# A change to a kernel

A Trainium2 kernel in raw Bass. Each change is traced through the code before it is run; then its result is given, and at the end why.

## The inputs

From the reference program:

~~~python
kernel_name = 'mk_vit_tower_postln_d2_tok_img1024_r4_2d4e43'
~~~

The reference program's inputs, by name, type and shape:

~~~text
x: float32 [16, 256, 64, 2]
L0_tok_log_dt: float32 [256]
L0_tok_inv_A_real: float32 [256, 64]
L0_tok_A_imag: float32 [256, 64]
L0_tok_B_ri: float32 [256, 64, 2]
L0_attn_Wqkv: float32 [256, 768]
L0_attn_bqkv: float32 [768]
L0_attn_Wout: float32 [256, 256]
L0_attn_bout: float32 [256]
L0_ffn_Wq: float32 [16, 64, 256]
L0_ffn_Wk: float32 [16, 64, 256]
L0_ffn_Wv: float32 [8, 64, 256]
L0_ffn_Ws: float32 [16, 8, 256]
L0_ffn_Wd: float32 [16, 8, 256]
L0_ffn_Wo: float32 [8, 256, 64]
L1_attn_basis: float32 [256, 128]
L1_attn_q_coeffs: float32 [64, 128]
L1_attn_k_coeffs: float32 [64, 128]
L1_attn_v_coeffs: float32 [64, 128]
L1_attn_o_coeffs: float32 [64, 128]
L1_attn_decay_logit: float32 []
L1_attn_out_scale: float32 []
L1_ffn_wq: float32 [256, 256]
L1_ffn_wk: float32 [64, 256]
L1_ffn_wv: float32 [64, 256]
L1_ffn_wo: float32 [256, 256]
L1_ffn_q_gain: float32 [16]
L1_ffn_k_gain: float32 [4]
L1_ffn_fc_s1: float32 [8, 256, 64]
L1_ffn_fc_s2: float32 [8, 1024, 64]
L1_ffn_fc_mix: float32 [8, 1024, 256]
L1_ffn_fc_logits: float32 [8]
L1_ffn_pj_s1: float32 [8, 1024, 64]
L1_ffn_pj_s2: float32 [8, 256, 64]
L1_ffn_pj_mix: float32 [8, 256, 1024]
L1_ffn_pj_logits: float32 [8]
~~~

## The kernel

This version passes the check below. Parts that the changes do not touch are left out, as marked.

~~~python
import numpy as np
import concourse.bass as bass
from concourse import mybir
from contextlib import ExitStack
F32 = mybir.dt.float32
BF16 = mybir.dt.bfloat16
U32 = mybir.dt.uint32
I32 = mybir.dt.int32
ALU = mybir.AluOpType
ACT = mybir.ActivationFunctionType
AX = mybir.AxisListType
P = 128
NSEQ, T, D = 16, 256, 256
NT = T // P
ND = D // P
NST = 64
BL = 64
NA = D // BL
HC = 16
NCH = P // HC
H, DH, E = 16, 64, 8
HKV, HD = 4, 16
HID, BLK, BANK = 1024, 64, 8
LN_EPS, RMS_EPS = 1e-5, 1e-6
NEG = -1e30
N_LOADS, N_CONSTS = 22, 9
PER_DVE, PER_POOL = 33, 3
class Signal:
    def __init__(self, sem, per, before=0):
        self.sem, self.per, self.before, self.n = sem, per, before, 0
    def at(self, b, k):
        return b * self.per + (self.before + k)
def tower_kernel(nc, ins, consts, out):
    ctx = ExitStack()
    with ctx:
        def sb(name, shape, dt=F32):
            return ctx.enter_context(nc.sbuf_tensor(name, shape, dt))
        def sem(name):
            return ctx.enter_context(nc.semaphore(name))
        x0s = nc.dram_tensor("x0s", (NA, NSEQ, T, BL), F32, kind="Internal").ap()
        fc_blocks = nc.dram_tensor("fc_blocks", (2, 2, D // BLK, BLK, BLK), F32, kind="Internal").ap()
        pj_blocks = nc.dram_tensor("pj_blocks", (2, 2, HID // BLK, BLK, BLK), F32, kind="Internal").ap()
        fc_fold = nc.dram_tensor("fc_fold", (2, 2, D // BLK, BLK, HID), F32, kind="Internal").ap()
        pj_fold = nc.dram_tensor("pj_fold", (2, 2, HID // BLK, BLK, D), F32, kind="Internal").ap()
        w_qkv = sb("w_qkv", [P, ND, 3 * D])
        b_qkv = sb("b_qkv", [P, 3 * D])
        w_out = sb("w_out", [P, ND, D])
        b_out = sb("b_out", [P, D])
        wq_t = sb("wq_t", [P, ND, H * DH])
        wk_t = sb("wk_t", [P, ND, H * DH])
        wv_t = sb("wv_t", [P, ND, E * DH])
        wg_t = sb("wg_t", [P, ND, 2 * H * E])
        wo_t = sb("wo_t", [P, E * DH // P, D])
        basis_t = sb("basis_t", [P, D])
        coef_t = sb("coef_t", [P, 4 * 64])
        w_lin = sb("w_lin", [P, ND, 192])
        ow_t = sb("ow_t", [64, D])
        w_gqa = sb("w_gqa", [P, ND, 384])
        wo_gqa = sb("wo_gqa", [P, ND, D])
        w_fc = sb("w_fc", [P, ND, HID])
        w_pj = sb("w_pj", [P, HID // P, D])
        ident = sb("ident", [P, P])
        ident_bf = sb("ident_bf", [P, P], BF16)
        causal_bf = sb("causal_bf", [P, 512], BF16)
        rank = sb("rank", [P, E])
        rope_c = sb("rope_c", [P, NT, 8])
        rope_s = sb("rope_s", [P, NT, 8])
        rope_ns = sb("rope_ns", [P, NT, 8])
        decay_w = sb("decay_w", [P, 384])
        gains = sb("gains", [P, H + HKV])
        minus_half = sb("minus_half", [P, 64])
        oscale = sb("oscale", [P, 1])
        small = sb("small", [P, 64])
        ones_row = sb("ones_row", [1, P])
        ARENA = 34000
        arena = sb("arena", [P, ARENA])
        class Places:
            def __init__(self):
                self.at = 0
            def take(self, *shape, parts=P):
                n = int(np.prod(shape))
                ap = arena[0:parts, self.at:self.at + n]
                self.at += n
                assert self.at <= ARENA, self.at
                if len(shape) == 2:
                    ap = ap.rearrange("p (a b) -> p a b", a=shape[0])
                if len(shape) == 3:
                    ap = ap.rearrange("p (a b c) -> p a b c", a=shape[0], b=shape[1])
                if len(shape) == 4:
                    ap = ap.rearrange("p (a b c d) -> p a b c d", a=shape[0], b=shape[1], c=shape[2])
                return ap
        setup = Places()
        raw_wq = setup.take(8, 256)
        raw_wk = setup.take(8, 256)
        raw_wv = setup.take(4, 256)
        raw_wg = setup.take(2, 256)
        raw_wo = setup.take(2, 512)
        raw_gqa = setup.take(3, 256)
        raw_wog = setup.take(2, 256)
        raw_basis = setup.take(2, 128)
        raw_coef = setup.take(2, 128)
        raw_x = setup.take(NSEQ, 2, NST * 2)
        end_raw = setup.at
        lin_mask = setup.take(384)
        par_t = setup.take(4, P)
        fold = Places()
        mix_raw = fold.take(2048)
        second = mix_raw
        s2_raw = fold.take(8, 64)
        s1_raw = fold.take(8, 64)
        s1_t = fold.take(1024, parts=64)
        u_t = fold.take(4096, parts=64)
        folded = fold.take(4096, parts=64)
        assert fold.at <= end_raw, (fold.at, end_raw)
        c_t = setup.take(2, NSEQ, P)
        pw = setup.take(10, 2, P)
        par = setup.take(12, P)
        q_tab = [setup.take(2, HC, BL) for _ in range(2)]
        w_tab = [setup.take(2, HC, NA, NSEQ) for _ in range(2)]
        tmp = setup.take(4, 512)
        tok = [setup.take(HC, BL) for _ in range(2)]
        b_ri = par[:, 3:5, :].rearrange("p a b -> p (a b)").rearrange("p (m r) -> p r m", r=2)
        par_out = [par[:, 9, :], par[:, 10, :], b_ri[:, 0, :], b_ri[:, 1, :]]
        idx_tab = sb("idx_tab", [1, 32], U32)
        idx_f = sb("idx_f", [1, 16])
        idx_g = sb("idx_g", [1, 8])
        loop = Places()
        x_in = loop.take(NT, D)
        h_t = loop.take(ND, T)
        qkv = loop.take(NT, 3 * D)
        kv_prod = loop.take(NT, D)
        qn_t = loop.take(ND, T)
        w_out_kv = loop.take(ND, D)
        x_bias = loop.take(NT, D)
        y = loop.take(NT, D)
        h1 = loop.take(NT, D)
        h2 = loop.take(NT, D)
        h3 = loop.take(NT, D)
        x2 = loop.take(NT, D)
        h_out = loop.take(NT, D)
        gates = loop.take(NT, 2 * H, E)
        gate_a = loop.take(NT * 2 * H, E)
        gate_b = loop.take(NT * 2 * H, E)
        largest = sb("largest", [P, NT * 2 * H])
        picked = loop.take(NT, 2 * H, E)
        gates_f = gates.rearrange("p t h e -> p (t h) e")
        picked_f = picked.rearrange("p t h e -> p (t h) e")
        esig = loop.take(NT, H, E)
        mix = loop.take(NT, H, E)
        maskd = loop.take(NT, H, E)
        v_exp = loop.take(NT, E * DH)
        qk_t = loop.take(8, 2, T)
        v_h = loop.take(NT, H * DH)
        prod = loop.take(8192)
        act_junk = arena[:, loop.at:loop.at + 4 * D].rearrange("p (a b) -> p a b", a=4)
        probs = [loop.take(NT, T) for _ in range(2)]
        probs_t = [loop.take(512) for _ in range(2)]
        att = loop.take(NT, H * DH)
        y_e = loop.take(NT, E * DH)
        negmax = sb("negmax", [P, 2, 2])
        sums = sb("sums", [P, NT, H])
        rinv = sb("rinv", [P, NT, H])
        stats = sb("stats", [P, NT, 6])
        mv = sb("mv", [P, NT, 2])
        rstd = sb("rstd", [P, NT])
        ve = sb("ve", [P, NT])
        ssq = sb("ssq", [P, NT, 2])
        rqk = sb("rqk", [P, NT, 2])
        junk = sb("junk", [P, 1])
        y_e_t = prod[:, 0:1024].rearrange("p (a b) -> p a b", a=4)
        qk_lin = qk_t[0:64, 0, :, :]
        v_lin = v_h[:, 0, 0:128].rearrange("p (a b) -> p a b", a=NT)
        d_lin = v_h[:, 0, 128:512]
        r_lin = v_h[0:64, 1, 0:256]
        qkv_g = qkv[:, :, 0:384]
        sq_g = prod[:, 1024:1664].rearrange("p (a b) -> p a b", a=NT)
        qn = prod[:, 2048:2688].rearrange("p (a b) -> p a b", a=NT)
        rot = prod[:, 3072:3712].rearrange("p (a b) -> p a b", a=NT)
        rot2 = prod[:, 4096:4736].rearrange("p (a b) -> p a b", a=NT)
        qk_pad = sb("qk_pad", [P, NT, 5, 4, 32])
        ssg = sb("ssg", [P, NT, H + HKV])
        rg = sb("rg", [P, NT, H + HKV])
        qk_gt = qk_t[:, 0:3, :, :].rearrange("p a b c -> p (a b c)")[:, 0:1280].rearrange("p (a b) -> p a b", a=5)
        att_g = att[:, 0, 0:512].rearrange("p (a b) -> p a b", a=NT)
        att_n = att[:, 0, 512:1024].rearrange("p (a b) -> p a b", a=NT)
        att_t = att[:, 1, 0:512].rearrange("p (a b) -> p a b", a=ND)
        relu = att[:, 1, 512:1024].rearrange("p (a b) -> p a b", a=2)
        hid = prod[:, 0:2048].rearrange("p (a b) -> p a b", a=8)
        banks = [ctx.enter_context(nc.psum_tensor(f"bank{i}", [P, 512], F32)) for i in range(8)]
        S_BANKS, T_BANKS, V_BANK, D_BANK, G_BANKS = banks[0:2], banks[2:4], banks[4], banks[5], banks[6:8]
        cst_in = sem("cst_in")
        par_in = sem("par_in")
        x_raw_in = sem("x_raw_in")
        w_in = sem("w_in")
        logits_in = sem("logits_in")
        dve_setup = sem("dve_setup")
        act_setup = sem("act_setup")
        pool_setup = sem("pool_setup")
        turn_full = sem("turn_full")
        turn_done = sem("turn_done")
        idx_ready = sem("idx_ready")
        coef_ready = sem("coef_ready")
        coef_sum = sem("coef_sum")
        roll_out = sem("roll_out")
        fold_in = sem("fold_in")
        fold_out = sem("fold_out")
        member_in = sem("member_in")
        folded_done = sem("folded_done")
        powers_ready = sem("powers_ready")
        tables_ready = sem("tables_ready")
        tok_full = sem("tok_full")
        tok_done = sem("tok_done")
        tok_out = [sem("tok_out0"), sem("tok_out1")]
        setup_done = sem("setup_done")
        dconst = sem("dconst")
        dve_par = sem("dve_par")
        dve_small = sem("dve_small")
        sig = {}
        def signal(name, per, before=0):
            sig[name] = Signal(sem(name), per, before)
            return sig[name]
        dve_step = signal("dve_step", PER_DVE)
        pool_step = signal("pool_step", PER_POOL)
        g_full = signal("g_full", 32)
        g_done = signal("g_done", 32, before=2)
        d_full = signal("d_full", 11)
        d_done = signal("d_done", 11, before=1)
        s_full = signal("s_full", 32)
        s_max = signal("s_max", 32)
        s_exp = signal("s_exp", 32, before=2)
        t_full = signal("t_full", 32)
        t_done = signal("t_done", 32, before=2)
        v_full = signal("v_full", 5)
        v_done = signal("v_done", 5, before=1)
        x_loaded = sem("x_loaded")
        x_in_free = sem("x_in_free")
        out_ready = signal("out_ready", 1)
        out_stored = sem("out_stored")
        squares = signal("squares", 1)
        qk_norm = signal("qk_norm", 1)
        kv_ready = signal("kv_ready", 1)
        bias_added = signal("bias_added", 1)
        h_ready = signal("h_ready", 3)
        var_ready = signal("var_ready", 4)
        rstd_ready = signal("rstd_ready", 4)
        gate_exp = signal("gate_exp", 1)
        vh_ready = signal("vh_ready", 1)
        ye_ready = signal("ye_ready", 1)
        msq = signal("msq", 2)
        ms_ready = signal("ms_ready", 2)
        rms_ready = signal("rms_ready", 2)
        xn_ready = signal("xn_ready", 2)
        sq_ready = signal("sq_ready", 1)
        ssg_ready = signal("ssg_ready", 1)
        rg_ready = signal("rg_ready", 1)
        qn_ready = signal("qn_ready", 1)
        rot_ready = signal("rot_ready", 1)
        attn_ready = signal("attn_ready", 1)
        relu_ready = signal("relu_ready", 4)
        hid_ready = signal("hid_ready", 4)
        block = ctx.enter_context(nc.Block())
        TURNS = []
        def weight_turns(raw, rows, cols, dst, scale=1.0):
            tiles = [raw[:, r, c * P:(c + 1) * P] for c in range(cols) for r in range(rows)]
            for n in range(0, len(tiles), 4):
                part = tiles[n:n + 4]
                TURNS.append((part, dst[:, n * P:(n + len(part)) * P], scale))
        flat = lambda t: t[:].rearrange("p a b -> p (a b)")
        PAR_TURNS = 1
        for c in range(0, NSEQ, 2):
            tiles = [raw_x[:, cc, :, :].rearrange("p g (n r) -> p r (g n)", r=2)[:, ri] for cc in (c, c + 1) for ri in (0, 1)]
            TURNS.append((tiles, c_t[:, :, c:c + 2, :].rearrange("p r c h -> p c r h"), 1.0))
        X_TURNS = len(TURNS)
        weight_turns(raw_wq, 8, 2, flat(wq_t), DH ** -0.5)
        weight_turns(raw_wk, 8, 2, flat(wk_t))
        weight_turns(raw_wv, 4, 2, flat(wv_t))
        weight_turns(raw_wg, 2, 2, flat(wg_t))
        weight_turns(raw_wo, 2, 4, flat(wo_t))
        weight_turns(raw_gqa, 3, 2, flat(w_gqa))
        weight_turns(raw_wog, 2, 2, flat(wo_gqa))
        weight_turns(raw_basis, 2, 1, basis_t[:])
        weight_turns(raw_coef, 2, 1, coef_t[:])
        N_TURNS = PAR_TURNS + len(TURNS)
        BANKS = [("fc", D // BLK, HID // BLK), ("pj", HID // BLK, D // BLK)]
        fold_turns_end = []
        for _, n_in, n_out in BANKS:
            for _ in range(2):
                turns = -(-n_in // 8) + 8 + n_in * n_out * BLK // 512
                fold_turns_end.append((fold_turns_end or [N_TURNS + 3])[-1] + turns)
        @block.sync
        def _(sp):
            sp.dma_start(ident[:], consts["c_ident"]).then_inc(cst_in, 16)
            with nc.allow_non_contiguous_dma(reason="256 values"):
                sp.dma_start(par[:, 0, 0:2], ins["L0_tok_log_dt"].rearrange("(g p) -> p g", p=P)).then_inc(par_in, 16)
            sp.dma_start(par[:, 1, :].rearrange("p (g n) -> p g n", g=2),
                         ins["L0_tok_inv_A_real"].rearrange("(g p) n -> p g n", p=P)).then_inc(par_in, 16)
            sp.dma_start(par[:, 2, :].rearrange("p (g n) -> p g n", g=2),
                         ins["L0_tok_A_imag"].rearrange("(g p) n -> p g n", p=P)).then_inc(par_in, 16)
            sp.dma_start(par[:, 3:5, :].rearrange("p a b -> p (a b)").rearrange("p (g n) -> p g n", g=2),
                         ins["L0_tok_B_ri"].rearrange("(g p) n r -> p g (n r)", p=P)).then_inc(par_in, 16)
            sp.dma_start(small[0:1, 0:8], ins["L1_ffn_fc_logits"].rearrange("(a n) -> a n", a=1)).then_inc(logits_in, 16)
            sp.dma_start(small[0:1, 8:16], ins["L1_ffn_pj_logits"].rearrange("(a n) -> a n", a=1)).then_inc(logits_in, 16)
            for g in range(2):
                sp.dma_start(raw_x[:, :, g, :], ins["x"][:, g * P:(g + 1) * P].rearrange("c p n r -> p c (n r)")).then_inc(x_raw_in, 16)
            cl = [(causal_bf[:], consts["c_causal"]), (rank[:], consts["c_rank"]),
                  (rope_c[:], consts["c_rope_c"]), (rope_s[:], consts["c_rope_s"]), (rope_ns[:], consts["c_rope_ns"]),
                  (decay_w[:], consts["c_decay"]),
                  (oscale[:], ins["L1_attn_out_scale"].rearrange("(a n) -> a n", a=1).to_broadcast([P, 1])),
                  (small[:, 40:41], ins["L1_attn_decay_logit"].rearrange("(a n) -> a n", a=1).to_broadcast([P, 1])),
                  (lin_mask, consts["c_causal_lin"])]
            assert len(cl) == N_CONSTS
            for dst, src in cl:
                sp.dma_start(dst, src).then_inc(dconst, 16)
            loads = [
                (raw_wq[:], ins["L0_ffn_Wq"].rearrange("h d c -> (h d) c").rearrange("(r p) c -> p r c", p=P)),
                (raw_wk[:], ins["L0_ffn_Wk"].rearrange("h d c -> (h d) c").rearrange("(r p) c -> p r c", p=P)),
                (raw_wv[:], ins["L0_ffn_Wv"].rearrange("h d c -> (h d) c").rearrange("(r p) c -> p r c", p=P)),
                (raw_wg[:, 0, :], ins["L0_ffn_Ws"].rearrange("h e c -> (h e) c")),
                (raw_wg[:, 1, :], ins["L0_ffn_Wd"].rearrange("h e c -> (h e) c")),
                (raw_gqa[:, 0:2, :], ins["L1_ffn_wq"].rearrange("(r p) c -> p r c", p=P)),
                (raw_gqa[0:64, 2, :], ins["L1_ffn_wk"]),
                (raw_gqa[64:128, 2, :], ins["L1_ffn_wv"]),
                (raw_wog[:], ins["L1_ffn_wo"].rearrange("(r p) c -> p r c", p=P)),
                (raw_basis[:], ins["L1_attn_basis"].rearrange("(r p) c -> p r c", p=P)),
                (raw_coef[0:64, 0, :], ins["L1_attn_q_coeffs"]),
                (raw_coef[64:128, 0, :], ins["L1_attn_k_coeffs"]),
                (raw_coef[0:64, 1, :], ins["L1_attn_v_coeffs"]),
                (raw_coef[64:128, 1, :], ins["L1_attn_o_coeffs"]),
                (w_qkv[:], ins["L0_attn_Wqkv"].rearrange("(t p) e -> p t e", p=P)),
                (w_out[:], ins["L0_attn_Wout"].rearrange("(t p) e -> p t e", p=P)),
                (b_qkv[:], ins["L0_attn_bqkv"].rearrange("(a n) -> a n", a=1).to_broadcast([P, 3 * D])),
                (b_out[:], ins["L0_attn_bout"].rearrange("(a n) -> a n", a=1).to_broadcast([P, D])),
                (gains[:, 0:H], ins["L1_ffn_q_gain"].rearrange("(a n) -> a n", a=1).to_broadcast([P, H])),
                (gains[:, H:H + HKV], ins["L1_ffn_k_gain"].rearrange("(a n) -> a n", a=1).to_broadcast([P, HKV])),
            ] + [(raw_wo[:, f, :].rearrange("p (e d) -> p e d", e=E),
                  ins["L0_ffn_Wo"][:, f * P:(f + 1) * P, :].rearrange("e p d -> p e d")) for f in range(2)]
            assert len(loads) == N_LOADS
            for dst, src in loads:
                sp.dma_start(dst, src).then_inc(w_in, 16)
            sp.wait_ge(idx_ready, 1)
            nth = 0
            n_roll = 0
            for bank, (name, n_in, n_out_blocks) in enumerate(BANKS):
                s1, s2, mixw = (ins[f"L1_ffn_{name}_{x}"] for x in ("s1", "s2", "mix"))
                blocks, foldd = (fc_blocks, fc_fold) if bank == 0 else (pj_blocks, pj_fold)
                for k in range(2):
                    idx = sp.value_load(idx_tab[0:1, 8 * bank + k:8 * bank + k + 1], min_val=0, max_val=BANK - 1)
                    shift = sp.value_load(idx_tab[0:1, 16 + 8 * bank + k:17 + 8 * bank + k], min_val=0, max_val=n_in - 1)
                    for copy in range(2):
                        sp.dma_start(blocks[k, copy], s1[idx].rearrange("(g c) d -> g c d", g=n_in)).then_inc(roll_out, 16)
                        n_roll += 16
                    if nth == 0:
                        sp.wait_ge(turn_done, N_TURNS)
                    else:
                        sp.wait_ge(fold_out, 32 * nth)
                        sp.wait_ge(turn_done, fold_turns_end[nth - 1])
                    ob = n_out_blocks * BLK // P
                    sp.dma_start(mix_raw.rearrange("p (r c) -> p r c", r=ob), mixw[idx].rearrange("(r p) c -> p r c", p=P)).then_inc(fold_in, 16)
                    sp.dma_start(s2_raw[:, 0:ob, :], s2[idx].rearrange("(r p) c -> p r c", p=P)).then_inc(fold_in, 16)
                    sp.wait_ge(roll_out, n_roll)
                    run = blocks[k].rearrange("u g c d -> (u g c) d")
                    sp.dma_start(s1_raw[:, 0:n_in // 2, :],
                                 run[bass.ds((n_in - shift) * BLK, n_in * BLK), :].rearrange("(g p) d -> p g d", p=P)).then_inc(fold_in, 16)
                    sp.wait_ge(turn_done, fold_turns_end[nth])
                    for copy in range(2):
                        sp.dma_start(foldd[k, copy].rearrange("g c o -> c g o"),
                                     folded.rearrange("p (g o) -> p g o", g=n_in)).then_inc(fold_out, 16)
                    nth += 1
                    sp.wait_ge(fold_out, 32 * nth)
                    run = foldd[k].rearrange("u g c o -> (u g c) o")
# ... lines 371 to 380 left out
            def load_x(b):
                for t in range(NT):
                    sp.dma_start(x_in[:, t, :].rearrange("p (a l) -> p a l", a=NA),
                                 x0s[:, b, t * P:(t + 1) * P, :].rearrange("a p l -> p a l")).then_inc(x_loaded, 16)
            def store(b):
                sp.wait_ge(out_ready.sem, out_ready.at(b, 1))
                sp.dma_start(out[b].rearrange("(t p) d -> p t d", p=P), h_out[:]).then_inc(out_stored, 16)
# ... lines 388 to 399 left out
        def _(pe):
            def transpose(o, i):
                k = i.shape[0]
                return pe.transpose(o, i, ident[0:k, 0:k])
# ... lines 404 to 406 left out
            def next_turn():
                n = turn[0]
                if n >= 4:
                    pe.wait_ge(turn_done, n - 3)
                turn[0] += 1
                return G4[n % 4]
# ... lines 413 to 491 left out
            with pe.Fori(0, NSEQ) as b:
                ring = {"g": 0, "d": 0}
                def g_bank():
                    pe.wait_ge(g_done.sem, g_done.at(b, ring["g"] - 1))
                    ring["g"] += 1
                    return G_BANKS[(ring["g"] - 1) % 2]
                def g_used(k=0):
                    pe.wait_ge(g_done.sem, g_done.at(b, ring["g"] - k))
                def d_bank():
                    pe.wait_ge(d_done.sem, d_done.at(b, ring["d"]))
                    ring["d"] += 1
                    return D_BANK
                def transpose_tokens(src):
                    bank = g_bank()
                    for dt in range(ND):
                        for t in range(NT):
                            last = transpose(bank[:, dt * T + t * P:dt * T + (t + 1) * P], src[:, t, dt * P:(dt + 1) * P])
                    last.then_inc(g_full.sem, 1)
                    g_used()
                def product(o, lhs, rhs, n):
                    for i in range(n):
                        last = pe.matmul(o, lhs(i), rhs(i), start=(i == 0), stop=(i == n - 1))
                    return last
# ... lines 515 to 554 left out
                def scores(n):
# ... lines 556 to 562 left out
                    else:
                        g, s = divmod(n - H, 4)
                        rows = slice(32 * s, 32 * s + HD)
                        pe.matmul(bank[:], ident_bf[:], causal_bf[:], start=True, stop=False, skip_group_check=True)
                        pe.matmul(bank[:, 0:P], qk_gt[rows, g, 0:P], qk_gt[rows, 4, 0:P], start=False, stop=True,
                                  skip_group_check=True)
# ... lines 569 to 571 left out
                def turn_probs(n):
                    pe.wait_ge(s_exp.sem, s_exp.at(b, n + 1))
                    pe.wait_ge(t_done.sem, t_done.at(b, n - 1))
                    bank = T_BANKS[n % 2]
                    at = 0
                    for j in range(NT):
                        for i in range(NT):
                            if n >= H and j > i:
                                continue
                            last = transpose(bank[:, at:at + P], probs[n % 2][:, i, j * P:(j + 1) * P])
                            at += P
                    last.then_inc(t_full.sem, 1)
# ... lines 584 to 606 left out
                def attention(first):
                    for n in range(first, first + H + 2):
                        if n < first + H:
                            scores(n)
                        if first < n <= first + H:
                            turn_probs(n - 1)
                        if n >= first + 2:
                            if n == 2:
                                pe.wait_ge(vh_ready.sem, vh_ready.at(b, 1))
                            weigh(n - 2)
# ... lines 617 to 663 left out
                for g0 in range(0, 5, 2):
# ... lines 665 to 667 left out
                    for g in range(g0, min(g0 + 2, 5)):
                        for t in range(NT):
                            last = transpose(bank[:, (g - g0) * T + t * P:(g - g0) * T + (t + 1) * P],
                                             qk_pad[:, t, g, :, :].rearrange("p s d -> p (s d)"))
                    last.then_inc(g_full.sem, 1)
                g_used()
# ... lines 674 to 695 left out
        def _(act):
# ... lines 697 to 700 left out
            act.activation(small[0:1, 18:20], small[0:1, 16:18], ACT.Exp).then_inc(act_setup, 1)
            act.wait_ge(dconst, 16 * N_CONSTS)
            act.activation(small[:, 41:42], small[:, 40:41], ACT.Exp, scale=-1.0).then_inc(act_setup, 1)
            act.wait_ge(dve_small, 2)
# ... lines 705 to 708 left out
            def bank_of_turn():
                act.wait_ge(turn_full, turn[0] + 1)
                turn[0] += 1
                return banks[4 + (turn[0] - 1) % 4]
# ... lines 713 to 773 left out
                def g_bank():
                    act.wait_ge(g_full.sem, g_full.at(b, n_g[0] + 1))
                    n_g[0] += 1
                    return G_BANKS[(n_g[0] - 1) % 2]
                def copy_turned(dst):
                    bank = g_bank()
                    act.activation(dst, bank[:].rearrange("p (a b) -> p a b", a=2), ACT.Copy).then_inc(g_done.sem, 1)
# ... lines 781 to 800 left out
                def exps(n):
                    act.wait_ge(s_max.sem, s_max.at(b, n + 1))
                    if n >= 2:
                        act.wait_ge(t_full.sem, t_full.at(b, n - 1))
                    head = n if n < H else 4 * ((n - H) % 4) + (n - H) // 4
                    for t in range(NT):
                        w = T if n < H else P * (t + 1)
                        last = act.activation(probs[n % 2][:, t, 0:w], S_BANKS[n % 2][:, t * T:t * T + w], ACT.Exp,
                                              bias=negmax[:, n % 2, t:t + 1], accum_out=sums[:, t, head:head + 1])
                    last.then_inc(s_exp.sem, 1)
                def probs_copy(n):
                    act.wait_ge(t_full.sem, t_full.at(b, n + 1))
                    w = 512 if n < H else 384
                    act.activation(probs_t[n % 2][:, 0:w], T_BANKS[n % 2][:, 0:w], ACT.Copy).then_inc(t_done.sem, 1)
                def attention(first):
                    for n in range(first, first + H + 2):
                        if n < first + H:
                            exps(n)
                        if first < n <= first + H:
                            probs_copy(n - 1)
                        if first == 0 and n >= 6 and (n - 2) % 4 == 0:
                            part_copy((n - 2) // 4 - 1)
                def part_copy(c):
                    act.wait_ge(v_full.sem, v_full.at(b, c + 1))
                    act.activation(att[:, :, 256 * c:256 * c + 256], V_BANK[:].rearrange("p (t d) -> p t d", t=NT),
                                   ACT.Copy).then_inc(v_done.sem, 1)
# ... lines 827 to 839 left out
                def mean_squares(src, k):
                    for t in range(NT):
                        last = act.activation(act_junk[:, t, :], src[:, t, :], ACT.Square, accum_out=ssq[:, t, 0:1])
                    last.then_inc(msq.sem, 1)
# ... lines 844 to 871 left out
        def _(dve):
            steps = [0]
            def link(ins):
                steps[0] += 1
                ins.then_inc(dve_setup, 1)
                dve.wait_ge(dve_setup, steps[0])
# ... lines 878 to 885 left out
            dve.tensor_tensor(two(u), two(ar), dtb, ALU.mult)
            link(dve.tensor_tensor(two(w), two(ai), dtb, ALU.mult))
            dve.tensor_scalar(t1, u, -0.5, None, ALU.mult)
            link(dve.tensor_scalar(t2, w, 0.5, None, ALU.mult))
            dve.tensor_scalar(u, t1, -1.0, 1.0, ALU.mult, ALU.add)
            link(dve.tensor_tensor(w, t2, t2, ALU.mult))
            link(dve.tensor_tensor(den, u, u, ALU.mult))
            link(dve.tensor_tensor(den, den, w, ALU.add))
            dve.tensor_tensor(ar, t1, t1, ALU.mult)
            link(dve.reciprocal(u, den))
            link(dve.tensor_tensor(ar, ar, w, ALU.add))
            link(dve.tensor_scalar(ar, ar, -1.0, 1.0, ALU.mult, ALU.add))
            link(dve.tensor_scalar(t2, t2, -2.0, None, ALU.mult))
            dve.tensor_tensor(t1, ar, u, ALU.mult)
            dve.tensor_tensor(t2, t2, u, ALU.mult).then_inc(dve_par, 1)
            dve.wait_ge(logits_in, 32)
            for k in range(2):
                link(dve.max(small[0:1, 48 + 8 * k:56 + 8 * k], small[0:1, 8 * k:8 * k + 8]))
                link(dve.max_index(idx_tab[0:1, 8 * k:8 * k + 8], small[0:1, 48 + 8 * k:56 + 8 * k], small[0:1, 8 * k:8 * k + 8]))
            link(dve.tensor_copy(idx_f[:], idx_tab[0:1, 0:16]))
            link(dve.tensor_scalar(idx_g[:], idx_f[:, 0:8], 4.0, -4.0, ALU.is_ge, ALU.mult))
            link(dve.tensor_tensor(idx_f[:, 0:8], idx_f[:, 0:8], idx_g[:], ALU.add))
            dve.tensor_copy(idx_tab[0:1, 16:32], idx_f[:]).then_inc(idx_ready, 1)
            top = small[0:1, 48:64].rearrange("p (k n) -> p k n", k=2)
            dve.tensor_tensor(small[0:1, 16:18], top[:, :, 1], top[:, :, 0], ALU.subtract).then_inc(dve_small, 1)
            dve.wait_ge(act_setup, 3)
            link(dve.tensor_scalar(small[0:1, 20:22], small[0:1, 18:20], 1.0, None, ALU.add))
            link(dve.reciprocal(small[0:1, 22:24], small[0:1, 20:22]))
            co = small[0:1, 24:28].rearrange("p (k n) -> p k n", k=2)
            dve.tensor_copy(co[:, :, 0], small[0:1, 22:24])
            dve.tensor_tensor(co[:, :, 1], small[0:1, 18:20], small[0:1, 22:24], ALU.mult).then_inc(coef_ready, 1)
            dve.wait_ge(act_setup, 4)
            dve.tensor_scalar(small[:, 42:43], small[:, 41:42], 1.0, 1.8e19, ALU.add, ALU.min).then_inc(dve_small, 1)
            dve.wait_ge(act_setup, 5)
            dve.tensor_scalar(small[:, 44:45], small[:, 43:44], -1.0, None, ALU.mult).then_inc(dve_small, 1)
            dve.wait_ge(turn_done, 1)
            dve.tensor_copy(pw[:, 0, 0, :], par_t[:, 0, :])
            link(dve.tensor_copy(pw[:, 0, 1, :], par_t[:, 1, :]))
            for k in range(7):
                re, im = pw[:, k, 0, :], pw[:, k, 1, :]
                dve.tensor_tensor(tmp[:, 0, 0:P], re, re, ALU.mult)
                dve.tensor_tensor(tmp[:, 1, 0:P], im, im, ALU.mult)
                link(dve.scalar_tensor_tensor(out=pw[:, k + 1, 1, :], in0=re, scalar=2.0, in1=im, op0=ALU.mult, op1=ALU.mult))
                link(dve.tensor_tensor(pw[:, k + 1, 0, :], tmp[:, 0, 0:P], tmp[:, 1, 0:P], ALU.subtract))
            link(dve.tensor_scalar(pw[:, 6:8, 1, :], pw[:, 6:8, 1, :], -1.0, None, ALU.mult))
            link(dve.tensor_scalar(pw[:, 9, :, :], par_t[:, 2:4, :], 2.0, None, ALU.mult))
            def cmul(o_re, o_im, a, bb, n, shape):
                t = [tmp[:, i, 0:n].rearrange("p (x y) -> p x y", x=shape[0]) for i in range(4)]
                dve.tensor_tensor(t[0], a[0], bb[0], ALU.mult)
                dve.tensor_tensor(t[1], a[1], bb[1], ALU.mult)
                dve.tensor_tensor(t[2], a[0], bb[1], ALU.mult)
                link(dve.tensor_tensor(t[3], a[1], bb[0], ALU.mult))
                dve.tensor_tensor(o_re, t[0], t[1], ALU.subtract)
                return dve.tensor_tensor(o_im, t[2], t[3], ALU.add)
            dve.wait_ge(turn_done, PAR_TURNS + X_TURNS)
            for ch in range(NCH):
                hs = slice(ch * HC, (ch + 1) * HC)
                q, wt = q_tab[ch % 2], w_tab[ch % 2]
                if ch >= 2:
                    dve.wait_ge(tok_full, 2 * (ch - 1))
                if ch < 2:
                    dve.memset(q[:, 0, :, 0:1], 1.0)
                    dve.memset(q[:, 1, :, 0:1], 0.0)
                dve.tensor_copy(q[:, 0, :, 1:2], pw[:, 0, 0, hs].unsqueeze(2))
                link(dve.tensor_copy(q[:, 1, :, 1:2], pw[:, 0, 1, hs].unsqueeze(2)))
                for k in range(1, 6):
                    n = 1 << k
                    pk = [pw[:, k, i, hs].unsqueeze(2).to_broadcast([P, HC, n]) for i in range(2)]
                    link(cmul(q[:, 0, :, n:2 * n], q[:, 1, :, n:2 * n], [q[:, i, :, 0:n] for i in range(2)], pk, HC * n, (HC, n)))
                bb = [pw[:, 9, i, hs].unsqueeze(2).to_broadcast([P, HC, NSEQ]) for i in range(2)]
                cc = [c_t[:, i, :, hs].rearrange("p c h -> p h c") for i in range(2)]
                link(cmul(wt[:, 0, :, 0, :], wt[:, 1, :, 0, :], cc, bb, HC * NSEQ, (HC, NSEQ)))
                for k, a in ((6, 1), (7, 2)):
                    m = NSEQ * a
                    flat_w = [wt[:, i, :, :, :].rearrange("p h a c -> p h (a c)") for i in range(2)]
                    pk = [pw[:, k, i, hs].unsqueeze(2).to_broadcast([P, HC, m]) for i in range(2)]
                    last = cmul(flat_w[0][:, :, m:2 * m], flat_w[1][:, :, m:2 * m], [f[:, :, 0:m] for f in flat_w], pk,
                                HC * m, (HC, m))
                    if a == 1:
                        link(last)
                last.then_inc(tables_ready, 1)
            dve.wait_ge(act_setup, 6)
            link(dve.tensor_tensor(decay_w[:], decay_w[:], lin_mask, ALU.mult))
            dve.wait_ge(w_in, 16 * N_LOADS)
            link(dve.tensor_scalar(gains[:, 0:H], gains[:, 0:H], HD ** -0.5, None, ALU.mult))
            dve.tensor_copy(ident_bf[:], ident[:])
            link(dve.memset(qk_pad[:].rearrange("p a b c d -> p (a b c d)"), 0.0))
            dve.wait_ge(folded_done, 2)
            dve.sem_inc(d_done.sem, 1)
            dve.sem_inc(setup_done, 1)
            dve.wait_ge(setup_done, 4)
            with dve.Fori(0, NSEQ) as b:
                n_step, n_d = [0], [0]
                def step(ins):
                    n_step[0] += 1
                    ins.then_inc(dve_step.sem, 1)
                    dve.wait_ge(dve_step.sem, dve_step.at(b, n_step[0]))
                def d_bank():
                    dve.wait_ge(d_full.sem, d_full.at(b, n_d[0] + 1))
                    n_d[0] += 1
                    return D_BANK
                def layer_norm(src, dst, k, done, n):
                    for t in range(NT):
                        last = dve.bn_stats(stats[:, t, :], src[:, t, :])
                    step(last)
                    dve.memset(junk[:], 0.0)
                    for t in range(NT):
                        last = dve.bn_aggr(mv[:, t, :], stats[:, t, :])
                    step(last)
                    dve.tensor_scalar(ve[:], mv[:, :, 1], LN_EPS, None, ALU.add).then_inc(var_ready.sem, 1)
                    dve.wait_ge(rstd_ready.sem, rstd_ready.at(b, k))
                    for t in range(NT):
                        last = dve.tensor_scalar(dst[:, t, :], src[:, t, :], mv[:, t, 0:1], rstd[:, t:t + 1],
                                                 ALU.subtract, ALU.mult)
                    last.then_inc(done.sem, 1)
                    dve.wait_ge(done.sem, done.at(b, n))
                for t in range(NT):
                    for half in range(2):
                        bank = d_bank()
                        cols = slice(384 * half, 384 * half + 384)
                        dve.tensor_tensor(qkv[:, t, cols], bank[:, 0:384], b_qkv[:, cols], ALU.add).then_inc(d_done.sem, 1)
                dve.wait_ge(d_done.sem, d_done.at(b, 4))
                dve.tensor_tensor(kv_prod[:], qkv[:, :, D:2 * D], qkv[:, :, 2 * D:3 * D], ALU.mult).then_inc(kv_ready.sem, 1)
                bank = d_bank()
                for dt in range(ND):
                    last = dve.tensor_scalar(w_out_kv[:, dt, :], w_out[:, dt, :], bank[:, dt:dt + 1], None, ALU.mult)
                last.then_inc(d_done.sem, 1)
                dve.wait_ge(bias_added.sem, bias_added.at(b, 1))
                bank = d_bank()
                for t in range(NT):
                    last = dve.scalar_tensor_tensor(out=y[:, t, :], in0=bank[:, t * D:(t + 1) * D], scalar=rqk[:, t, 0:1],
                                                    in1=x_bias[:, t, :], op0=ALU.mult, op1=ALU.add)
                last.then_inc(d_done.sem, 1)
                dve.wait_ge(d_done.sem, d_done.at(b, 6))
                layer_norm(y, h1, 1, h_ready, 1)
                dve.wait_ge(g_done.sem, g_done.at(b, 4))
                step(dve.tensor_scalar(esig[:], esig[:], 1.0, None, ALU.add))
                step(dve.reciprocal(esig[:], esig[:]))
                def top(src, dst):
                    shape = [P, NT * 2 * H, E]
                    step(dve.tensor_reduce(largest[:], src, AX.X, ALU.max))
                    step(dve.tensor_tensor(gate_a, src, largest[:].unsqueeze(2).to_broadcast(shape), ALU.is_equal))
                    step(dve.tensor_tensor(gate_a, gate_a, rank[:].unsqueeze(1).to_broadcast(shape), ALU.mult))
                    step(dve.tensor_reduce(largest[:], gate_a, AX.X, ALU.max))
                    step(dve.tensor_tensor(dst, gate_a, largest[:].unsqueeze(2).to_broadcast(shape), ALU.is_equal))
                top(gates_f, gate_b)
                step(dve.scalar_tensor_tensor(out=gates_f, in0=gate_b, scalar=NEG, in1=gates_f, op0=ALU.mult, op1=ALU.add))
                top(gates_f, picked_f)
                step(dve.tensor_tensor(picked_f, picked_f, gate_b, ALU.add))
                step(dve.tensor_tensor(mix[:], esig[:], picked[:, :, 0:H, :], ALU.mult))
                dve.wait_ge(g_done.sem, g_done.at(b, 6))
                pr = prod.rearrange("p (h e d) -> p h e d", h=H, e=E)
# ... lines 1038 to 1045 left out
                def maxima(n):
                    dve.wait_ge(s_full.sem, s_full.at(b, n + 1))
                    if n >= 2:
                        dve.wait_ge(s_exp.sem, s_exp.at(b, n - 1))
                    dve.tensor_reduce(negmax[:, n % 2, :], S_BANKS[n % 2][:].rearrange("p (t j) -> p t j", t=NT), AX.X, ALU.max,
                                      negate=True).then_inc(s_max.sem, 1)
# ... lines 1052 to 1064 left out
                def add_residual(res, dst, k):
                    bank = d_bank()
                    dve.tensor_tensor(dst[:], bank[:].rearrange("p (t d) -> p t d", t=NT), res[:], ALU.add).then_inc(d_done.sem, 1)
                    dve.wait_ge(d_done.sem, d_done.at(b, k))
# ... lines 1069 to 1074 left out
                def rms_scale(src, k):
                    dve.wait_ge(msq.sem, msq.at(b, k))
                    dve.tensor_scalar(ve[:], ssq[:, :, 0], 1.0 / D, RMS_EPS, ALU.mult, ALU.add).then_inc(ms_ready.sem, 1)
                    dve.wait_ge(rms_ready.sem, rms_ready.at(b, k))
                    for t in range(NT):
                        last = dve.tensor_scalar(y[:, t, :], src[:, t, :], rstd[:, t:t + 1], None, ALU.mult)
                    last.then_inc(xn_ready.sem, 1)
# ... lines 1082 to 1093 left out
                dve.tensor_tensor(att_n.rearrange("p t (h d) -> p t h d", d=HD), att_g.rearrange("p t (h d) -> p t h d", d=HD),
                                  rinv[:].unsqueeze(3).to_broadcast([P, NT, H, HD]), ALU.mult).then_inc(attn_ready.sem, 1)
                add_residual(h3, x2, 10)
                rms_scale(x2, 2)
                add_residual(x2, y, 11)
                dve.wait_ge(out_stored, b * 16 + 16)
                layer_norm(y, h_out, 4, out_ready, 1)
                assert n_d[0] == 11 and n_step[0] == dve_step.per, (n_d, n_step)
        @block.gpsimd
        def _(pool):
            for bank in range(2):
                pool.wait_ge(member_in, 32 * (bank + 1))
                dst = (w_fc, w_pj)[bank][:].rearrange("p a b -> p (a b)")
                pool.tensor_tensor(dst, dst, second, ALU.add).then_inc(folded_done, 1)
            pool.wait_ge(folded_done, 2)
            pool.sem_inc(setup_done, 2)
            pool.wait_ge(setup_done, 4)
            with pool.Fori(0, NSEQ) as b:
                n_step = [0]
                def step(ins):
                    n_step[0] += 1
                    ins.then_inc(pool_step.sem, 1)
                    pool.wait_ge(pool_step.sem, pool_step.at(b, n_step[0]))
                def inverse_root(dst, src, n, done):
                    pool.tensor_tensor(dst, src, minus_half[:, 0:n], ALU.pow).then_inc(done.sem, 1)
                pool.wait_ge(x_loaded, b * 32 + 32)
                pool.tensor_tensor(x_bias[:], x_in[:], b_out[:].unsqueeze(1).to_broadcast([P, NT, D]),
                                   ALU.add).then_inc(bias_added.sem, 1)
                pool.wait_ge(squares.sem, squares.at(b, 1))
                inverse_root(rqk[:].rearrange("p a b -> p (a b)"), ssq[:].rearrange("p a b -> p (a b)"), 4, qk_norm)
                pool.wait_ge(var_ready.sem, var_ready.at(b, 1))
                inverse_root(rstd[:], ve[:], 2, rstd_ready)
                pool.wait_ge(var_ready.sem, var_ready.at(b, 2))
                inverse_root(rstd[:], ve[:], 2, rstd_ready)
                pool.wait_ge(var_ready.sem, var_ready.at(b, 3))
                inverse_root(rstd[:], ve[:], 2, rstd_ready)
                pool.wait_ge(ms_ready.sem, ms_ready.at(b, 1))
                inverse_root(rstd[:], ve[:], 2, rms_ready)
                pool.wait_ge(ssg_ready.sem, ssg_ready.at(b, 1))
                step(pool.tensor_tensor(rg[:].rearrange("p a b -> p (a b)"), ssg[:].rearrange("p a b -> p (a b)"),
                                        minus_half[:, 0:40], ALU.pow))
                pool.tensor_tensor(rg[:], rg[:], gains[:].unsqueeze(1).to_broadcast([P, NT, H + HKV]), ALU.mult).then_inc(rg_ready.sem, 1)
                pool.wait_ge(qn_ready.sem, qn_ready.at(b, 1))
                NH = H + HKV
                for t in range(NT):
                    hd = lambda a: a[:, t, :].rearrange("p (h z d) -> p h z d", h=NH, z=2)
                    wide = [P, NH, 8]
                    cs, sn, ns = (r[:, t, :].unsqueeze(1).to_broadcast(wide) for r in (rope_c, rope_s, rope_ns))
                    src, a, c = hd(qn), hd(rot), hd(rot2)
                    pool.tensor_tensor(a[:, :, 0, :], src[:, :, 0, :], cs, ALU.mult)
                    pool.tensor_tensor(a[:, :, 1, :], src[:, :, 1, :], cs, ALU.mult)
                    pool.tensor_tensor(c[:, :, 0, :], src[:, :, 1, :], sn, ALU.mult)
                    step(pool.tensor_tensor(c[:, :, 1, :], src[:, :, 0, :], ns, ALU.mult))
                    q4 = lambda x: x[:, t, 0:256].rearrange("p (s g d) -> p s g d", s=4, g=4)
                    for s in range(4):
                        pool.tensor_tensor(qk_pad[:, t, 0:4, s, 0:HD], q4(rot)[:, s], q4(rot2)[:, s], ALU.add)
                    k4 = lambda x: x[:, t, 256:320].rearrange("p (s d) -> p s d", s=4)
                    last = pool.tensor_tensor(qk_pad[:, t, 4, :, 0:HD], k4(rot), k4(rot2), ALU.add)
                last.then_inc(rot_ready.sem, 1)
                pool.wait_ge(ms_ready.sem, ms_ready.at(b, 2))
                inverse_root(rstd[:], ve[:], 2, rms_ready)
                pool.wait_ge(var_ready.sem, var_ready.at(b, 4))
                inverse_root(rstd[:], ve[:], 2, rstd_ready)
                assert n_step[0] == pool_step.per, n_step
def constants():
    import ml_dtypes
    i = np.arange(P)
    causal = np.zeros((P, 4, P), np.float32)
    causal[:, 0] = causal[:, 3] = np.where(i[None, :] > i[:, None], NEG, 0.0)
    causal[:, 1] = NEG
    pos = np.arange(T, dtype=np.float32)
    inv = (1.0 / np.float32(10000.0) ** (np.arange(0, HD, 2, dtype=np.float32) / np.float32(HD))).astype(np.float32)
    angle = (pos[:, None] * inv[None, :]).astype(np.float32).astype(np.float64)
    turned = lambda a: np.ascontiguousarray(a.astype(np.float32).reshape(NT, P, 8).transpose(1, 0, 2))
    gap = np.concatenate([i[:, None] - i[None, :], i[:, None] + P - np.arange(T)[None, :]], axis=1)
    return {
        "c_ident": np.eye(P, dtype=np.float32),
        "c_causal": causal.reshape(P, 4 * P).astype(ml_dtypes.bfloat16),
        "c_rank": np.tile(np.arange(E, 0, -1, dtype=np.float32), (P, 1)),
        "c_rope_c": turned(np.cos(angle)),
        "c_rope_s": turned(np.sin(angle)),
        "c_rope_ns": turned(-np.sin(angle)),
        "c_decay": np.maximum(gap - 1, 0).astype(np.float32),
        "c_causal_lin": (gap > 0).astype(np.float32),
    }
def kernel(**inputs):
    import concourse.bacc as bacc
    from concourse.bass_utils import run_bass_kernel_spmd as run
    nc = bacc.Bacc("TRN2", target_bir_lowering=False, num_devices=1)
    arrays, ins, consts = {}, {}, {}
    for table, given in ((ins, inputs), (consts, constants())):
        for name, a in given.items():
            a = np.ascontiguousarray(a)
            a = a.reshape(a.shape or (1,))
            arrays[name] = a
            table[name] = nc.dram_tensor(name, a.shape, mybir.dt.from_np(a.dtype), kind="ExternalInput").ap()
    out = nc.dram_tensor("out", (NSEQ, T, D), F32, kind="ExternalOutput").ap()
    tower_kernel(nc, ins, consts, out)
    r = run(nc, [arrays], core_ids=[0])
    return r.results[0]["out"]
~~~

## The check

Each version is built for the chip and then run in the instruction-level simulator with its race detector on. The run must end, and the outputs must be finite and agree with the reference within bounds. A version can fail by a data race, a semaphore race, a deadlock, NaN or inf, wrong values, a read of memory that it has not written, or a refusal by the build. The simulator fills memory that was never written with NaN and refuses most reads of bytes that still belong to an earlier tile.

## Change 1, to the kernel above

~~~diff
--- before.py
+++ after.py
@@ -178,6 +178,7 @@
         rot = prod[:, 3072:3712].rearrange("p (a b) -> p a b", a=NT)
         rot2 = prod[:, 4096:4736].rearrange("p (a b) -> p a b", a=NT)
         qk_pad = sb("qk_pad", [P, NT, 5, 4, 32])
+        causal_f = qk_pad[:].rearrange("p a b c d -> p (a b c d)")[:, 0:512]
         ssg = sb("ssg", [P, NT, H + HKV])
         rg = sb("rg", [P, NT, H + HKV])
         qk_gt = qk_t[:, 0:3, :, :].rearrange("p a b c -> p (a b c)")[:, 0:1280].rearrange("p (a b) -> p a b", a=5)
@@ -302,7 +303,7 @@
             sp.dma_start(small[0:1, 8:16], ins["L1_ffn_pj_logits"].rearrange("(a n) -> a n", a=1)).then_inc(logits_in, 16)
             for g in range(2):
                 sp.dma_start(raw_x[:, :, g, :], ins["x"][:, g * P:(g + 1) * P].rearrange("c p n r -> p c (n r)")).then_inc(x_raw_in, 16)
-            cl = [(causal_bf[:], consts["c_causal"]), (rank[:], consts["c_rank"]),
+            cl = [(causal_f, consts["c_causal"]), (rank[:], consts["c_rank"]),
                   (rope_c[:], consts["c_rope_c"]), (rope_s[:], consts["c_rope_s"]), (rope_ns[:], consts["c_rope_ns"]),
                   (decay_w[:], consts["c_decay"]),
                   (oscale[:], ins["L1_attn_out_scale"].rearrange("(a n) -> a n", a=1).to_broadcast([P, 1])),
@@ -969,6 +970,8 @@
             dve.wait_ge(w_in, 16 * N_LOADS)
             link(dve.tensor_scalar(gains[:, 0:H], gains[:, 0:H], HD ** -0.5, None, ALU.mult))
             dve.tensor_copy(ident_bf[:], ident[:])
+            dve.wait_ge(dconst, 16 * N_CONSTS)
+            link(dve.tensor_copy(causal_bf[:], causal_f))
             link(dve.memset(qk_pad[:].rearrange("p a b c d -> p (a b c d)"), 0.0))
             dve.wait_ge(folded_done, 2)
             dve.sem_inc(d_done.sem, 1)
@@ -1156,7 +1159,6 @@
                 inverse_root(rstd[:], ve[:], 2, rstd_ready)
                 assert n_step[0] == pool_step.per, n_step
 def constants():
-    import ml_dtypes
     i = np.arange(P)
     causal = np.zeros((P, 4, P), np.float32)
     causal[:, 0] = causal[:, 3] = np.where(i[None, :] > i[:, None], NEG, 0.0)
@@ -1168,7 +1170,7 @@
     gap = np.concatenate([i[:, None] - i[None, :], i[:, None] + P - np.arange(T)[None, :]], axis=1)
     return {
         "c_ident": np.eye(P, dtype=np.float32),
-        "c_causal": causal.reshape(P, 4 * P).astype(ml_dtypes.bfloat16),
+        "c_causal": causal.reshape(P, 4 * P),
         "c_rank": np.tile(np.arange(E, 0, -1, dtype=np.float32), (P, 1)),
         "c_rope_c": turned(np.cos(angle)),
         "c_rope_s": turned(np.sin(angle)),
~~~

### Trace

1. The diff, in its order.
   - `causal_f` is a new name: the first 512 fp32 columns of `qk_pad`, flattened to 2·5·4·32 = 1280 columns.
   - In `cl`, the destination of `c_causal` changes from `causal_bf` to `causal_f`, still counted on `dconst`.
   - On DVE two statements are inserted: a wait `dconst >= 16 * N_CONSTS`, and a linked `tensor_copy(causal_bf[:], causal_f)` before the memset of `qk_pad`.
   - In `constants`, the `ml_dtypes` import goes and `c_causal` becomes fp32.

2. Shapes and dtypes. `qk_pad` has no dtype argument, so it is F32. The rearrange is the one the memset already uses, and the slice 0:512 lies inside 1280. Dim 0 steps one row and the later dim stays inside the row. `consts["c_causal"]` is (128, 512) float32 and its DRAM tensor takes its dtype from the array. The sync DMA is therefore fp32 to fp32. The Trainium skill's DMA page ties a cast to the GpSimd queue; no cast happens here, as the conversion is on DVE. Legal.

3. Is `ml_dtypes` needed elsewhere in `constants`? The function is printed whole, and its only use was the `.astype` on `c_causal`. No name is left dangling.

4. Who writes `causal_f` before the copy reads it? The list `cl` has 9 entries, matching `N_CONSTS`; each DMA adds 16, for a total of 144. The new wait asks for 16·9 = 144, the full sum, so an early partial count from a sibling DMA cannot satisfy it. The DMA page warns that intermediate values prove nothing about landed bytes; 144 is not intermediate. All 512 columns read by the copy are written by that one DMA.

5. Can that wait hang? SP issues the `cl` loop before `sp.wait_ge(idx_ready, 1)`, with no wait in front of it. ACT also waits on `dconst` at the same value ahead of its `act_setup` increments, and DVE had already waited for `act_setup` 6. Nothing printed decrements `dconst`. The wait is met without help from DVE.

6. Does the memset overwrite `causal_f` too soon? The inserted line is `link(dve.tensor_copy(causal_bf[:], causal_f))`, and `link` increments `dve_setup` and waits for `steps[0]`. The memset is issued only after the copy has completed, closing the write-after-read hazard. The memset against the DMA's write to the same bytes is ordered by the wait of step 4. All 1280 columns are zeroed afterwards, so the padding columns 16:32 are zero again for the transposes.

7. Link counts. If `steps[0]` was s after the `gains` link, the copy makes it s+1 and the memset s+2; increments and wait values grow together. `dve_setup` is raised only by `link` in printed code, and the added step sits near the end, leaving earlier values unchanged. The neighbouring `dve.tensor_copy(ident_bf[:], ident[:])` carries no semaphore itself, but it precedes a linked DVE instruction as before, and that queue is strict FIFO. It touches neither `causal_f` nor `causal_bf`, so the new copy has no dependency on it.

8. Is PE's read of `causal_bf` ordered after the new writer? Formerly a DMA wrote it; now DVE does. The read is `pe.matmul(bank[:], ident_bf[:], causal_bf[:], ...)` for n >= 16. In the loop, PE's first `d_bank` waits for `d_done.at(0, 0)` = 0·11 + 1 + 0 = 1. The first increment is `dve.sem_inc(d_done.sem, 1)`, placed after both links have waited. The opening of `scores` is left out, but `turn_probs` waits on `s_exp`, which follows ACT's wait on `s_max` and hence DVE's loop work. Later trips only reread a constant, with no further writer.

9. Other users of `qk_pad`. Pool writes it in the loop after `pool.wait_ge(setup_done, 4)`. Pool adds 2 and DVE adds 1 after the memset; the remaining increment is in lines left out, though Pool also waits on `qn_ready` first. PE reads it only after Pool's rotation. During setup no printed line other than the DMA, copy and memset touches it, and it is a tensor of its own outside `arena`.

10. Values. The array is 0 or -1e30, flattened in the same order. -1e30 is within bf16 range and stays a huge finite negative after conversion, so masked exponentials still go to zero. The output is SBUF, so PSUM's narrow-write hazard does not arise; both operands start at partition 0, so there is no quadrant conflict. No allocation grows.

11. Weighing. The riskiest access is the staging in `qk_pad`: a DMA write, a DVE read, then a zeroing of the same bytes. The full `dconst` wait closes the first edge and `link` on the copy closes the second; `d_done` carries the new writer to PE. What remains is only unseen setup code. A pass is forecast.

Verdict before the run: it passes the check (chance of passing: 95 in 100).

### Result

The version passed the check.

## Why change 1 passed

A near version was refused by the build:

~~~text
AssertionError: ran out of SBUF while allocating tensor qk_pad (dt.float32[128, 2, 5, 4, 32]); need 5120B, have 4380B (base=224964, top=229344)
  line 1192, in kernel: tower_kernel(nc, ins, consts, out)
  line 181, in tower_kernel: qk_pad = sb("qk_pad", [P, NT, 5, 4, 32])
  line 37, in sb: return ctx.enter_context(nc.sbuf_tensor(name, shape, dt))
~~~

From that version to this one:

~~~diff
--- before.py
+++ after.py
@@ -73,5 +73,5 @@
         small = sb("small", [P, 64])
         ones_row = sb("ones_row", [1, P])
-        ARENA = 34432
+        ARENA = 34000
         arena = sb("arena", [P, ARENA])
         class Places:
@@ -103,5 +103,4 @@
         end_raw = setup.at
         lin_mask = setup.take(384)
-        causal_f = setup.take(512)
         par_t = setup.take(4, P)
         fold = Places()
@@ -180,4 +179,5 @@
         rot2 = prod[:, 4096:4736].rearrange("p (a b) -> p a b", a=NT)
         qk_pad = sb("qk_pad", [P, NT, 5, 4, 32])
+        causal_f = qk_pad[:].rearrange("p a b c d -> p (a b c d)")[:, 0:512]
         ssg = sb("ssg", [P, NT, H + HKV])
         rg = sb("rg", [P, NT, H + HKV])
@@ -971,5 +971,6 @@
             link(dve.tensor_scalar(gains[:, 0:H], gains[:, 0:H], HD ** -0.5, None, ALU.mult))
             dve.tensor_copy(ident_bf[:], ident[:])
-            dve.tensor_copy(causal_bf[:], causal_f)
+            dve.wait_ge(dconst, 16 * N_CONSTS)
+            link(dve.tensor_copy(causal_bf[:], causal_f))
             link(dve.memset(qk_pad[:].rearrange("p a b c d -> p (a b c d)"), 0.0))
             dve.wait_ge(folded_done, 2)
~~~

`causal_f` is a view of `qk_pad`, which already existed, so the staging buffer adds no SBUF. `ARENA` stays at 34000.

The near version took 512 floats for it with `setup.take(512)`. The setup takes otherwise end at 33920 floats, so it needed exactly 34432, and its `ARENA` was raised by 432 floats, or 1728 B per partition. The message names the next large buffer: `qk_pad` needs 5120 B and has 4380 B, a shortage of 740 B. With 34000 the same point has 6108 B, leaving about 960 B after `qk_pad`; `ssg` and `rg` take 320 B of that. The deciding rule, that all live tensors fit the partition, comes from the message.

Sharing makes order the risk. `dve.wait_ge(dconst, 16 * N_CONSTS)` asks for 144, all nine loads, before the copy. `link(dve.tensor_copy(causal_bf[:], causal_f))` completes the copy before the memset zeroes the same bytes. The near build stopped earlier, so it shows nothing about these two lines; the sharing without them is not run. The `dconst` wait likely repeats an order that ACT's own `dconst` wait gives DVE through `act_setup`.

On a chip. No chip run of this version is shown, and a pass in the simulator leaves that open.

The trace in hindsight. The forecast was right. Steps 4 and 6 decided it: the wait for 9·16 = 144, then the linked copy before the memset. Step 10's "No allocation grows" matches the code, since `causal_f` is a view and `ARENA` is unchanged.

Step 5 is false in "ahead of its `act_setup` increments": the Exp into `small[0:1, 18:20]` raises `act_setup` before ACT's `dconst` wait. The later Exp into `small[:, 41:42]` follows it, so the conclusion stands.

Steps 7 and 9 lean on printed lines only for other uses of `dve_setup` and `qk_pad`. Step 8 leaves the opening of `scores` unseen. The simulator pass settles these doubts for the checker.

To carry over. When a constant is staged through a buffer that is zeroed later, check that its load has fully landed before the copy and that the copy completes before the zeroing. If it gets its own arena space instead, add the growth in bytes against the tensors allocated after the arena.
